# A change to a kernel

A Trainium2 kernel in Tile for eight cores. Each change is traced through the code before it is run; then its result is given, and at the end why.

## The inputs

From the reference program:

~~~python
kernel_name = 'mk_seq_preln_d1_jaxref_r8_029e04'
~~~

The reference program's inputs, by name, type and shape, before any split over the cores:

~~~text
L0_attn_hidden_states: bfloat16 [2, 2048, 128]
L0_attn_qkv_w: bfloat16 [3072, 128]
L0_attn_z_w: bfloat16 [1024, 128]
L0_attn_b_w: bfloat16 [8, 128]
L0_attn_a_w: bfloat16 [8, 128]
L0_attn_conv_w: bfloat16 [3072, 1, 4]
L0_attn_dt_bias: bfloat16 [8]
L0_attn_A_log: bfloat16 [8]
L0_attn_norm_w: bfloat16 [128]
L0_attn_out_w: bfloat16 [128, 1024]
L0_ffn_W_router: bfloat16 [128, 8]
L0_ffn_b_router: bfloat16 [8]
L0_ffn_W1: bfloat16 [8, 128, 512]
L0_ffn_b1: bfloat16 [8, 512]
L0_ffn_W2: bfloat16 [8, 512, 128]
L0_ffn_b2: bfloat16 [8, 128]
~~~

## The kernel

This version passes the check below.

~~~python
from concourse import mybir
import concourse.bass as bass
BF = mybir.dt.bfloat16
F32 = mybir.dt.float32
ACT = mybir.ActivationFunctionType
ALU = mybir.AluOpType
AX = mybir.AxisListType
GROUPS = [list(range(8))]
P = 128
DELTA = 0.08
TT_BIAS = 0
OT_BIAS = 0.8
MOE_PRIO = (0.0, -14.47, 3.29, -9.22)
FFN_PRIO = (3.11, 1.04, -1.04, 7.58)
INV_PRIO = (10.26, 0.0, 0.0, 0.0)
CHAIN_PRIO = (-5.6, -2.67, 0.25, 3.18)
OUT_PRIO = -5.25
PREP_PRIO = (1.92, 1.92, 1.92, 1.92)
PREPB_PRIO = (-24.89, -0.83, -11.37, -4.61)
CP_BIAS = 0.1
DELTA = 0.08
TT_BIAS = 0.2
OT_BIAS = 0
MOE_PRIO = (-2.83, -2.94, 4.36, 16.68)
FFN_PRIO = (3.11, 1.04, 7.09, 7.58)
INV_PRIO = (10.26, 0.0, 0.0, 0.0)
CHAIN_PRIO = (-5.6, -2.67, 0.25, 3.18)
OUT_PRIO = -5.25
PREP_PRIO = (1.92, 1.92, 1.92, 9.65)
PREPB_PRIO = (-20.19, 0.74, -12.94, -5.84)
CP_BIAS = 0
DELTA = 0.0
TT_BIAS = 0.2
OT_BIAS = 0
MOE_PRIO = (-1.15, -2.94, 4.36, -16.42)
FFN_PRIO = (3.11, 1.04, 7.09, 7.58)
INV_PRIO = (10.26, 0.0, 0.0, 0.0)
CHAIN_PRIO = (-5.6, -2.67, 0.25, 3.18)
OUT_PRIO = -5.25
PREP_PRIO = (1.92, 1.92, 1.92, 9.65)
PREPB_PRIO = (-20.19, 0.74, -12.94, -5.84)
CP_BIAS = 0
ACT_E = (0, 4, 5, 6, 7)
SWP = 0
BLW = 1.0
PLANS = 1
SPLIT_E = (0, 3, 4, 6)
PL_BIAS = 0.6
def input_shard_spec():
    m = ("core_a", "core_b", "hbm")
    return {
        "L0_attn_hidden_states": ("core_a", ("core_b", "hbm"), None),
        "L0_attn_z_w": (m, None),
        "L0_attn_b_w": (m, None),
        "L0_attn_a_w": (m, None),
        "L0_attn_dt_bias": (m,),
        "L0_attn_A_log": (m,),
    }
class Lazy:
    def __init__(self, fn, root=None):
        self._fn, self._v, self._done, self._root = fn, None, False, root or self
        self._w = self._r = 0.0
        self._writer, self._readers = None, []
        self._bank = None
    def get(self):
        if not self._done:
            self._v, self._done = self._fn(), True
        return self._v
    def __getitem__(self, i):
        return Lazy(lambda: self.get()[i], self._root)
    def __getattr__(self, n):
        if n.startswith("_"):
            raise AttributeError(n)
        return lambda *a, **k: Lazy(lambda: getattr(self.get(), n)(*a, **k), self._root)
def val(x):
    return x.get() if isinstance(x, Lazy) else x
class Op:
    def __init__(self, choices, fn, outs, ins):
        self.choices, self.fns = choices, [fn]
        self.outs = {id(o._root): o._root for o in outs if isinstance(o, Lazy)}
        self.ins = {id(o._root): o._root for o in ins if isinstance(o, Lazy)}
class Task:
    def __init__(self, gen, prio, t):
        self.gen, self.prio, self.t, self.flag, self.ops, self.last, self.done = gen, prio, t, None, [], {}, False
        self.key, self.n, self.prev, self.after = None, 0, None, []
        self.tl = t
class Sched:
    NB = 6
    SLOTS, REFILL = 2.03, 3.65
    TICK, T0, COLS, SLOW = 3.413, 0.54, 3500, 1.62
    def tick(self, b):
        return int((b - self.T0) // self.TICK)
    def rate(self, b):
        i = self.tick(b)
        return 1.0 if self.dry or i < 1 or self.cols.get(i - 1, 0) >= self.COLS else self.SLOW
    def fetch(self, b, c, n):
        self.slot += n
        if self.slot >= 256:
            self.slot -= 256
            self.blk = max(self.blk + self.REFILL, b + c * (1 - self.slot / n))
    def __init__(self, nc):
        self.nc, self.nalloc, self.filling = nc, 0, True
        self.level, self.dry, self.known = {}, False, []
        self.reset()
    def reset(self):
        self.eng = dict(PE=0.0, ACT=0.0, DVE=0.0, Pool=0.0, DMA=0.0)
        self.flags, self.tasks, self.cur, self.order, self.setter = {}, [], None, [], {}
        self.free, self.now, self.mode = [0.0] * self.NB, 0.0, 128
        self.cols = {}
        self.slot, self.blk = 137.0, -9.0
        for z in self.known:
            z._w = z._r = 0.0
            z._writer, z._readers = None, []
    def plan(self):
        self.dry = True
        self.run()
        self.dry = False
        tail = {}
        for o in reversed(self.order):
            v = tail.get(id(o), 0.0) + (min(c[1] for c in o.choices) if o.choices else 0.0)
            self.level[o.key] = max(v, tail.get(("n", id(o)), 0.0))
            v = self.level[o.key]
            for q, lat in o.preds:
                tail[id(q)] = max(tail.get(id(q), 0.0), v + lat)
            if o.before is not None:
                tail[("n", id(o.before))] = max(tail.get(("n", id(o.before)), 0.0), v)
        self.reset()
    def tile(self, pool, *a, **k):
        z = Lazy(lambda: pool.tile(*a, **k))
        if self.cur is None:
            self.known.append(z)
        return z
    def psum(self, shape, dtype):
        if self.cur is None:
            self.nalloc += 1
            i = self.nalloc % self.NB
            return self.psp.tile(shape, dtype, name=f"ps{i}", tag=f"ps{i}")
        z = Lazy(None)
        z._fn = lambda: self.psp.tile(shape, dtype, name=f"ps{z._bank}", tag=f"ps{z._bank}")
        z._bank = -1
        return z
    def rec(self, choices, fn, outs, ins, merge=False):
        ops = self.cur.ops
        if merge and ops and ops[-1].merge == merge:
            o = ops[-1]
            o.choices = [("PE", o.choices[0][1] + choices[0][1])]
            n = Op(choices, fn, outs, ins)
            o.fns += n.fns
            o.outs.update(n.outs)
            o.ins.update(n.ins)
        else:
            o = Op(choices, fn, outs, ins)
            o.merge = merge
            ops.append(o)
    def cut(self):
        if self.cur.ops and self.cur.ops[-1].merge:
            self.cur.ops[-1].merge = -self.cur.ops[-1].merge
    def mm(self, out, lhsT, rhs, start=True, stop=True, n=128):
        self.rec([("PE", max(0.03, n / 1950.0))], lambda e: self.nc.tensor.matmul(val(out), lhsT=val(lhsT), rhs=val(rhs), start=start, stop=stop),
                 [out], [lhsT, rhs], 128)
    def mt(self, out, lhsT, rhs, r, c, start=True, stop=True, n=64):
        self.rec([("PE", 0.0075 * n / 64)], lambda e: self.nc.tensor.matmul(val(out), lhsT=val(lhsT), rhs=val(rhs), start=start, stop=stop, tile_position=(64 * r, 64 * c)),
                 [out], [lhsT, rhs], 64)
    def tr(self, out, in_, ident, n=128):
        self.rec([("PE", max(0.03, n / 1950.0))], lambda e: self.nc.tensor.transpose(val(out), val(in_), val(ident)), [out], [in_], 128)
    def copy(self, out, in_, n, neg=False):
        def fn(e):
            if e == "ACT":
                if neg:
                    return self.nc.scalar.activation(val(out), val(in_), ACT.Copy, scale=-1.0)
                return self.nc.scalar.copy(val(out), val(in_))
            if neg:
                return self.nc.vector.tensor_scalar(val(out), val(in_), -1.0, None, ALU.mult)
            return self.nc.vector.tensor_copy(val(out), val(in_))
        self.rec([("ACT", 0.06 + n * 0.83e-3), ("DVE", 0.07 + n * 1.04e-3, CP_BIAS)], fn, [out], [in_])
    def relu(self, out, in_, n):
        def fn(e):
            if e == "ACT":
                return self.nc.scalar.activation(val(out), val(in_), ACT.Relu)
            return self.nc.vector.tensor_scalar(val(out), val(in_), 0.0, None, ALU.max)
        self.rec([("ACT", 0.06 + n * 0.83e-3), ("DVE", 0.07 + n * 1.04e-3, CP_BIAS)], fn, [out], [in_])
    def act(self, c, out, in_, f, **k):
        outs = [out] + [k[x] for x in ("accum_out",) if x in k]
        self.rec([("ACT", c)], lambda e: self.nc.scalar.activation(val(out), val(in_), f, **{x: val(y) for x, y in k.items()}),
                 outs, [in_] + list(k.values()))
    def _proxy(self, e, c):
        sched = self
        class R:
            def __getattr__(self, name):
                def call(*a, **k):
                    outs = [k["out"]] if "out" in k else [a[0]]
                    ins = list(a[0 if "out" in k else 1:]) + [v for x, v in k.items() if x != "out"]
                    eng = sched.nc.vector if e == "DVE" else sched.nc.gpsimd
                    sched.rec([(e, c)], lambda _: getattr(eng, name)(*[val(x) for x in a], **{x: val(y) for x, y in k.items()}), outs, ins)
                return call
        return R()
    def dve(self, c):
        return self._proxy("DVE", c)
    def pool(self, c):
        return self._proxy("Pool", c)
    def tt(self, out, a, b, op, n):
        self.rec([("Pool", 0.06 + n * 1.9e-3), ("DVE", 0.54, TT_BIAS)],
                 lambda e: (self.nc.gpsimd if e == "Pool" else self.nc.vector).tensor_tensor(val(out), val(a), val(b), op), [out], [a, b])
    def flex(self, cd, cq, name, *a, **k):
        self.rec([("DVE", cd), ("Pool", cq, PL_BIAS)],
                 lambda e: getattr(self.nc.gpsimd if e == "Pool" else self.nc.vector, name)(*[val(x) for x in a], **{x: val(y) for x, y in k.items()}),
                 [a[0]], list(a[1:]))
    def call(self, c, lat, fn, outs, ins):
        self.rec([("Pool", c)], lambda e: fn(), outs, ins)
        self.cur.ops[-1].lat = lat
    def set(self, flag):
        self.rec([], lambda e: None, [], [])
        self.cur.ops[-1].flag = flag
    def spawn(self, gen, prio=0.0, at=0.0, key=None):
        t = Task(gen, prio, max(self.now, at))
        t.key = key
        self.tasks.append(t)
    def refill(self, t):
        while not t.ops and not t.done:
            if t.flag is not None:
                if t.flag not in self.flags:
                    return
                t.t = max(t.t, self.flags[t.flag])
                if self.dry and self.setter[t.flag] is not None:
                    t.after.append(self.setter[t.flag])
                t.flag = None
            self.cur = t
            try:
                r = next(t.gen)
                t.flag = r[0] if isinstance(r, tuple) else r if isinstance(r, str) else None
            except StopIteration:
                t.done = True
            t.last = {}
            for o in t.ops:
                o.key = (t.key, t.n)
                t.n += 1
            for i, o in enumerate(t.ops):
                for z in (*o.outs.values(), *o.ins.values()):
                    if z._bank is not None:
                        t.last[id(z)] = o
        if t.done and not t.ops:
            self.tasks.remove(t)
    def start(self, t, o):
        s = t.t
        for z in o.ins.values():
            s = max(s, z._w)
        nb = 0
        for z in o.outs.values():
            s = max(s, z._w if z._bank is None or z._bank >= 0 else 0.0, z._r)
            nb += z._bank == -1
        if nb:
            fr = sorted(f for f in self.free)
            s = max(s, fr[nb - 1])
        best = None
        for e, c, *bias in o.choices:
            sw = 0.12 if e == "PE" and abs(o.merge) != self.mode else 0.0
            b = max(s, self.eng[e]) + sw
            if e == "PE":
                c *= self.rate(b)
                n = self.SLOTS * len(o.fns)
                if self.slot + n > 256:
                    c = max(c, self.blk + self.REFILL - b + c * (self.slot + n - 256) / n)
            k = b + c + sum(bias)
            if best is None or k < bk:
                best, bk = (b, e, c), k
        return best or (max(s, t.tl), None, 0.0)
    def fill(self, until, mode):
        gap = until - self.eng["PE"]
        sw = 0.12 * (self.mode != 128) + 0.12 * (mode != 128)
        i = self.tick(self.eng["PE"])
        have = self.cols.get(i, 0) - self.COLS * (until - self.T0 - i * self.TICK) / self.TICK
        if not self.filling or gap < (0.45 if have > 300 else 0.25) + sw:
            return
        i = min(range(self.NB), key=lambda i: self.free[i])
        if self.free[i] > self.eng["PE"]:
            return
        z = self.psp.tile([P, 512], F32, name=f"ps{i}", tag=f"ps{i}")
        n, at = int((gap - sw - 0.04) * 1900 / self.rate(self.eng["PE"])), self.eng["PE"]
        while n >= 128:
            m = min(n // 128 * 128, 512)
            n -= m
            self.fetch(at, m / 1950, 2)
            self.tc.keep_in_program_order(self.nc.tensor.matmul(z[:, 0:m], lhsT=self.wu[:, 0:P], rhs=self.wu[:, 0:m], start=True, stop=True))
            k = self.tick(at)
            self.cols[k] = self.cols.get(k, 0) + m
            at += m / 1900 * self.rate(at)
        self.mode = 128
    def run(self):
        while self.tasks:
            for t in list(self.tasks):
                self.refill(t)
            cand = [(self.start(t, t.ops[0]), t) for t in self.tasks if t.ops]
            if not cand:
                break
            def at(x):
                return x[0][0] + (SWP if x[0][1] == "PE" and abs(x[1].ops[0].merge) != self.mode else 0.0)
            first = min(map(at, cand))
            (b, e, c), t = max((x for x in cand if at(x) <= first + DELTA), key=lambda x: (x[1].prio + BLW * self.level.get(x[1].ops[0].key, 0.0), -x[0][0]))
            o = t.ops.pop(0)
            assert b < 1e8, "psum"
            fin = b + c
            self.now = b
            if self.dry:
                self.order.append(o)
                o.before, t.prev = t.prev, o
                o.preds, t.after = [(q, 0.0) for q in t.after], []
                for z in o.ins.values():
                    if z._writer is not None:
                        o.preds.append((z._writer, 0.2 if z._bank is not None else 0.1))
                for z in o.outs.values():
                    o.preds += [(q, 0.1) for q in z._readers]
                for z in o.ins.values():
                    z._readers.append(o)
                for z in o.outs.values():
                    z._writer, z._readers = o, []
            if e is None:
                self.flags[o.flag] = b
                self.setter[o.flag] = o.before if self.dry else None
                continue
            for z in (*o.outs.values(), *o.ins.values()):
                if z._bank == -1:
                    z._bank = min(range(self.NB), key=lambda i: self.free[i])
                    self.free[z._bank] = 1e9
            if e == "PE" and not self.dry:
                r = self.rate(b)
                self.fill(b, abs(o.merge))
                c *= self.rate(b) / r
                fin = c + b
                i = self.tick(b)
                w = sum(x[1] for x in o.choices) * (1950 if abs(o.merge) == 128 else 4267)
                f = min(1.0, ((i + 1) * self.TICK + self.T0 - b) / max(c, 1e-6))
                self.cols[i] = self.cols.get(i, 0) + w * f
                self.cols[i + 1] = self.cols.get(i + 1, 0) + w * (1 - f)
            self.cur = t
            self.eng[e] = fin
            if hasattr(o, "lat"):
                self.eng["DMA"] = max(self.eng["DMA"] + 2.0, fin + 2.7)
            if e == "PE":
                self.fetch(b, min(c, sum(x[1] for x in o.choices)), self.SLOTS * len(o.fns))
                self.mode = abs(o.merge)
            lat = getattr(o, "lat", 0.2 if e == "PE" else 0.1)
            t.tl = fin + lat
            for fn in o.fns if not self.dry else ():
                ins = fn(e)
                if e != "DMA" and ins is not None:
                    self.tc.keep_in_program_order(ins)
                    print("MM", ins.ins.name, e, round(b, 3), round(c, 3), t.gen.__name__)
            for z in o.ins.values():
                z._r = max(z._r, fin + 0.1)
            for z in o.outs.values():
                z._w = max(z._w, fin + lat)
            for z in (*o.outs.values(), *o.ins.values()):
                if z._bank is not None and z._bank >= 0 and t.last.get(id(z)) is o:
                    self.free[z._bank] = fin + 0.1
        assert not self.tasks
def kernel(tc, ins, outs):
    nc = tc.nc
    x_d = ins["L0_attn_hidden_states"]
    out = outs[0]
    sc = Sched(nc)
    with tc.sbuf_pool(name="c", bufs=1) as cp, tc.sbuf_pool(name="w", bufs=2) as wp, tc.sbuf_pool(name="v", bufs=1) as vp, \
         tc.psum_pool(name="ps", bufs=1) as psp, \
         tc.psum_pool(name="pc", bufs=1) as pc:
        sc.psp, sc.tc = psp, tc
        xln = vp.tile([P, 8, P], BF, name="ev1")
        xl, xn = xln[:, 0:4], xln[:, 4:8]
        nc.sync.dma_start(out=xl, in_=x_d[0].rearrange("(c t) d -> t c d", t=P))
        pid = nc.gpsimd.partition_id()
        wq = cp.tile([P, 3, P], BF, name="wq")
        nc.gpsimd.dma_start(out=wq[:], in_=ins["L0_attn_qkv_w"].rearrange("(j h c) d -> h c j d", j=3, h=8)[bass.ds(pid, 1)].rearrange("a c j d -> (a c) j d"))
        cw = cp.tile([P, 3, 4], BF, name="cw")
        nc.gpsimd.dma_start(out=cw[:], in_=ins["L0_attn_conv_w"].rearrange("(j h c) o k -> h c j (o k)", j=3, h=8)[bass.ds(pid, 1)].rearrange("a c j k -> (a c) j k"))
        wz = cp.tile([P, P], BF, name="wz")
        nc.scalar.dma_start(out=wz[:], in_=ins["L0_attn_z_w"][:, :])
        wba = cp.tile([P, 2], BF, name="wba")
        nc.scalar.dma_start(out=wba[:, 0:1], in_=ins["L0_attn_b_w"].rearrange("o d -> d o"))
        nc.scalar.dma_start(out=wba[:, 1:2], in_=ins["L0_attn_a_w"].rearrange("o d -> d o"))
        dta = cp.tile([P, 2], BF, name="dta")
        nc.scalar.dma_start(out=dta[:, 0:1], in_=ins["L0_attn_dt_bias"][:].partition_broadcast(P))
        nc.scalar.dma_start(out=dta[:, 1:2], in_=ins["L0_attn_A_log"][:].partition_broadcast(P))
        xr = vp.tile([P, 8, P], BF, name="ev0")[0:64]
        nc.sync.dma_start(out=xr, in_=x_d[0].rearrange("(t s) d -> t s d", s=8))
        ones = cp.tile([P, P], BF, name="ones")
        nc.vector.memset(ones[:], 1.0)
        def sel(name, op, pat, cm, base=0, parts=P):
            t = cp.tile([parts, P], BF, name=name)
            nc.gpsimd.affine_select(out=t[:], in_=ones[0:parts], pattern=[[pat, P]], compare_op=op, fill=0.0, base=base, channel_multiplier=cm)
            return t
        ident = sel("ident", ALU.is_equal, 1, -1)
        mU = sel("mU", ALU.is_ge, 1, -1)
        mL = sel("mL", ALU.is_gt, -1, 1)
        E1 = sel("E1", ALU.is_equal, 1, -1, base=-64)
        mh = cp.tile([P, 8], F32, name="mh")
        nc.vector.memset(mh[:], -0.5)
        wu = cp.tile([P, 512], BF, name="wu")
        nc.vector.memset(wu[:], 0.0)
        sc.wu = wu
        pw = sc.psum([P, 512], F32)
        pin = tc.keep_in_program_order
        def warm(n):
            for _ in range(n):
                pin(nc.tensor.matmul(pw[:], lhsT=wu[:, 0:P], rhs=wu[:], start=True, stop=True))
        pz = sc.psum([P, 4, P], BF)
        pin(nc.tensor.transpose(pz[:, 0], wz[:], ident[:]))
        warm(3)
        with tc.high_priority():
            st = wp.tile([P, 4, 6], F32, name="st")
            mv = wp.tile([P, 4, 2], F32, name="mv")
            for c in range(4):
                nc.vector.bn_stats(st[:, c], xl[:, c])
            for c in range(4):
                nc.vector.bn_aggr(mv[:, c], st[:, c])
            rs = wp.tile([P, 4], F32, name="rs")
            nc.vector.tensor_scalar(rs[:], mv[:, :, 1], 1e-5, None, ALU.add)
            nc.gpsimd.tensor_tensor(rs[:], rs[:], mh[:, 0:4], ALU.pow)
            pt = sc.psum([P, 4, P], BF)
            for c in range(4):
                nc.vector.tensor_scalar(xn[:, c], xl[:, c], mv[:, c, 0:1], rs[:, c:c + 1], ALU.subtract, ALU.mult)
                pin(nc.tensor.transpose(pt[:, c], xn[:, c], ident[:]))
            xmine = cp.tile([P, 512], BF, name="xmine")
            nc.scalar.copy(xmine[:].rearrange("h (c t) -> h c t", c=4), pt[:])
        xg = cp.tile([P, 8, 512], BF, name="xg")
        xm = cp.tile([P, 8, P], BF, name="xm")
        nc.gpsimd.memset(xm[64:P], 0.0)
        with tc.collective(replica_groups=GROUPS, shared_outs=[xg[:], xm[0:64]], sems=2) as cc:
            s0, s1 = cc.sems
            inc = cc.remote_dma_broadcast_einops(xg[:], xmine[:], remote_sem=s0, repeat="R p f -> S p R f")
            cc.wait_inc(s0, inc, acquire=[xg[:]])
            inc = cc.remote_dma_broadcast_einops(xm[0:64], xr, remote_sem=s1, rearrange="R t S d -> S t R d")
            cc.wait_inc(s1, inc, acquire=[xm[0:64]])
        cwf = cp.tile([P, 3, 4], F32, name="cwf")
        warm(2)
        pin(nc.vector.tensor_copy(cwf[:], cw[:]))
        wT = cp.tile([P, 3, 4, P], BF, name="wT")
        for j in (1, 0, 2):
            ws = wp.tile([P, 4, P], BF, name="ws")
            for k in range(4):
                pin(nc.vector.tensor_scalar(ws[:, k], wq[:, j], cwf[:, j, k:k + 1], None, ALU.mult))
            pt = sc.psum([P, 4, P], BF)
            for k in range(4):
                pin(nc.tensor.transpose(pt[:, k], ws[:, k], ident[:]))
            pin(nc.scalar.copy(wT[:, j], pt[:]))
        wzT = cp.tile([P, P], BF, name="wzT")
        nc.scalar.copy(wzT[:], pz[:, 0])
        dtf = cp.tile([P, 2], F32, name="dtf")
        pin(nc.vector.tensor_copy(dtf[:, 0:1], dta[:, 0:1]))
        nc.scalar.activation(dtf[:, 1:2], dta[:, 1:2], ACT.Exp)
        xf = xg[:].rearrange("p r f -> p (r f)")
        xp = []
        for b in range(2):
            t = cp.tile([P, 3 + 512], BF, name=f"xp{b}")
            nc.gpsimd.memset(t[:, 0:3], 0.0)
            nc.vector.tensor_copy(t[:, 3:515], xg[:, b * 4])
            xp.append(t)
        wo = cp.tile([P, 8, P], BF, name="wo")
        nc.sync.dma_start(out=wo[:], in_=ins["L0_attn_out_w"].rearrange("o (r v) -> o r v", r=8))
        nw = cp.tile([P, 1], BF, name="nw")
        nc.sync.dma_start(out=nw[:], in_=ins["L0_attn_norm_w"].rearrange("(v o) -> v o", o=1))
        wr = cp.tile([P, 8], BF, name="wr")
        nc.sync.dma_start(out=wr[:], in_=ins["L0_ffn_W_router"][:, :])
        br = cp.tile([P, 8], BF, name="br")
        nc.sync.dma_start(out=br[:], in_=ins["L0_ffn_b_router"][:].partition_broadcast(P))
        w1 = cp.tile([P, 8, 512], BF, name="w1")
        nc.vector.tensor_copy(w1[0:1, 0, 0:1], xm[0:1, 0, 0:1])
        nc.sync.dma_start(out=w1[:], in_=ins["L0_ffn_W1"].rearrange("e d f -> d e f"))
        w2 = cp.tile([P, 8, 4, P], BF, name="w2")
        nc.vector.tensor_copy(w2[0:1, 0, 0, 0:1], xm[0:1, 0, 0:1])
        nc.sync.dma_start(out=w2[:], in_=ins["L0_ffn_W2"].rearrange("e (k f) d -> f e k d", f=P))
        b1r = cp.tile([P, P], BF, name="b1r")
        nc.gpsimd.memset(b1r[32:64], 0.0)
        nc.gpsimd.memset(b1r[64:P], 0.0)
        nc.sync.dma_start(out=b1r[0:32], in_=ins["L0_ffn_b1"].rearrange("e (k f) -> (e k) f", f=P))
        b2 = cp.tile([8, P], BF, name="b2")
        nc.sync.dma_start(out=b2[:], in_=ins["L0_ffn_b2"][:, :])
        warm(6)
        def win(g, k, c=None):
            lo, n = (0, 512) if c is None else (c * P, P)
            if g % 4 == 0:
                return xp[g // 4][:, lo + k:lo + k + n]
            return xf[:, g * 512 - 3 + lo + k:g * 512 - 3 + lo + k + n]
        nbeta = cp.tile([P, 8, 4], F32, name="nbeta")
        gbf = cp.tile([P, 8, 4], BF, name="gbf")
        gx = cp.tile([P, 3, 8, 4], F32, name="gx")
        wk = cp.tile([P, 8, 4], F32, name="wk")
        def gates():
            pba = sc.psum([P, 8, 4, 2], F32)
            for g in range(8):
                for c in range(4):
                    sc.mm(pba[:, g, c], win(g, 3, c), wba[:], n=2)
            e1 = sc.tile(cp, [P, 8, 4], F32, name="e1")
            a1 = sc.tile(cp, [P, 8, 4], F32, name="a1")
            a2 = sc.tile(cp, [P, 8, 4], F32, name="a2")
            sc.dve(0.1).tensor_scalar(a1[:], pba[:, :, :, 1], dtf[:, 0:1], None, ALU.add)
            sc.act(0.1, e1[:], pba[:, :, :, 0], ACT.Exp, scale=-1.0)
            sc.dve(0.1).tensor_scalar(a2[:], a1[:], -1.0, None, ALU.mult)
            sc.dve(0.1).tensor_tensor(a2[:], a1[:], a2[:], ALU.min)
            sc.act(0.1, a2[:], a2[:], ACT.Exp)
            sc.act(2.7, a2[:], a2[:], ACT.Ln, bias=1.0)
            sc.dve(0.1).tensor_scalar(e1[:], e1[:], -1.0, -1.0, ALU.mult, ALU.add)
            sc.dve(0.3).reciprocal(nbeta[:], e1[:])
            sc.dve(0.1).scalar_tensor_tensor(a2[:], a1[:], 0.0, a2[:], ALU.max, ALU.add)
            sc.dve(0.1).tensor_scalar(gbf[:], a2[:], dtf[:, 1:2], -1.0, ALU.mult, ALU.mult)
            sc.set("gbf")
            yield
            pg = sc.psum([P, 3, 32], F32)
            for i, l in enumerate((mU, mL, ones)):
                sc.mm(pg[:, i], l[:], gbf[:].rearrange("p g c -> p (g c)"), n=32)
            sc.act(0.2, gx[:].rearrange("p i g c -> p i (g c)"), pg[:], ACT.Exp)
            sc.dve(0.1).tensor_tensor(wk[:], gx[:, 1], nbeta[:], ALU.mult)
            sc.set("gates")
            yield
        D = {(p, b): {} for p in range(4) for b in range(2)}
        def bc(ap):
            return ap[:, :, None].to_broadcast([P, 4, P])
        def prep_a(p, b):
            g = b * 4 + p
            sc.cur.prio = PREP_PRIO[p]
            if p > 1:
                yield f"A{p - 2}{b}"
            d = D[p, b]
            qk = d["qk"] = sc.tile(wp, [P, 4, 2, P], BF, name=f"qk{b}")
            for j, slot in ((1, 0), (0, 1)):
                ps = sc.psum([P, 4, P], F32)
                for k in range(4):
                    sc.mm(ps[:], wT[:, j, k], win(g, k), start=(k == 0), stop=(k == 3), n=512)
                    if k == 1:
                        sc.cut()
                sc.copy(qk[:, :, slot], ps[:], 512)
                yield
            sc.set(f"qk{p}{b}")
            yield "gbf"
            gU = sc.tile(vp, [P, 4, P], BF, name=f"gU{b}")
            sc.pool(0.6).affine_select(out=gU[:], in_=bc(gbf[:, g]), pattern=[[0, 4], [1, P]], compare_op=ALU.is_ge, fill=0.0, base=0, channel_multiplier=-1)
            yield
            psD = sc.psum([P, 4, P], F32)
            sc.mm(psD[:], mL[:], gU[:], n=512)
            Dx = sc.tile(vp, [P, 4, P], BF, name=f"Dx{b}")
            sc.act(0.48, Dx[:], psD[:], ACT.Exp)
            yield
            psb = sc.psum([P, 4, P], F32)
            sc.mm(psb[:], ones[:], gU[:], n=512)
            eb = sc.tile(vp, [P, 4, P], BF, name=f"eb{b}")
            sc.act(0.48, eb[:], psb[:], ACT.Exp)
            yield -1
            Db = sc.tile(vp, [P, 4, P], BF, name=f"Db{b}")
            sc.tt(Db[:], Dx[:], bc(nbeta[:, g]), ALU.mult, 512)
            Dm = sc.tile(vp, [P, 4, 2, P], BF, name=f"Dm{b}")
            for s, op in ((0, ALU.is_gt), (1, ALU.is_ge)):
                sc.pool(0.6).affine_select(out=Dm[:, :, s], in_=Db[:], pattern=[[0, 4], [1, P]], compare_op=op, fill=0.0, base=0, channel_multiplier=-1)
            yield
            MP = d["MP"] = sc.tile(cp, [P, 4, 2, P], BF, name=f"MP{g}")
            for h in range(2):
                pg = sc.psum([P, 2, 2, P], F32)
                for c in range(2):
                    sc.mm(pg[:, c], qk[:, 2 * h + c, 0], qk[:, 2 * h + c], n=256)
                sc.dve(0.6).tensor_tensor(MP[:, 2 * h:2 * h + 2], pg[:], Dm[:, 2 * h:2 * h + 2], ALU.mult)
                yield
            sc.set(f"MP{p}{b}")
            Qe = d["Qe"] = sc.tile(cp, [P, 4, P], BF, name=f"Qe{g}")
            sc.tt(Qe[:], qk[:, :, 1], eb[:], ALU.mult, 512)
            sc.set(f"Qe{p}{b}")
            yield
        def prep_b(p, b):
            g = b * 4 + p
            sc.cur.prio = PREPB_PRIO[p]
            d = D[p, b]
            V = d["V"] = sc.tile(cp, [P, 4, P], BF, name=f"V{g}")
            psv = sc.psum([P, 4, P], F32)
            for c in range(4):
                for k in range(4):
                    sc.mm(psv[:, c], win(g, k, c), wT[:, 2, k], start=(k == 0), stop=(k == 3))
                sc.cut()
            sc.copy(V[:], psv[:], 512, neg=True)
            yield
            psz = sc.psum([P, 4, P], F32)
            for c in range(4):
                sc.mm(psz[:, c], win(g, 3, c), wzT[:])
            th = sc.tile(vp, [P, 4, P], BF, name=f"th{b}")
            sc.act(0.48, th[:], psz[:], ACT.Tanh, scale=0.5)
            zg = d["zg"] = sc.tile(cp, [P, 4, P], BF, name=f"zg{g}")
            sc.dve(0.6).scalar_tensor_tensor(zg[:], th[:], 1.0, psz[:], ALU.add, ALU.mult)
            yield f"qk{p}{b}"
            qk = d["qk"]
            yield "gates"
            if p > 1:
                yield f"W{p - 2}{b}"
            Kt = d["Kt"] = sc.tile(cp, [P, 4, P], BF, name=f"Kt{g}")
            Ke = d["Ke"] = sc.tile(vp, [P, 4, P], BF, name=f"Ke{b}{p % 2}")
            pk = sc.psum([P, 4, P], BF)
            for c in range(4):
                sc.tr(pk[:, c], qk[:, c, 0], ident[:])
            Kc = sc.tile(vp, [P, 4, P], BF, name=f"Kc{b}")
            sc.copy(Kc[:], pk[:], 512)
            sc.tt(Ke[:], Kc[:], bc(gx[:, 0, g]), ALU.mult, 512)
            sc.tt(Kt[:], Kc[:], bc(wk[:, g]), ALU.mult, 512)
            yield
            yield f"Qe{p}{b}"
            sc.set(f"A{p}{b}")
            yield
        Ys = {}
        for p in range(4):
            for b in range(2):
                Y = Ys[p, b] = sc.tile(cp, [P, 4, P], BF, name=f"Y{b * 4 + p}")
                Y.get(); nc.gpsimd.memset(Y[64:P, :, 0:64].get(), 0.0)
        def invert(p, bb):
            for b in (bb,):
                if p > 1:
                    yield f"W{p - 2}{b}"
                yield f"MP{p}{b}", 2
            Nf, T, F, Z = {}, {}, {}, {}
            for b in (bb,):
                MP = D[p, b]["MP"]
                Nf[b] = sc.tile(vp, [P, 4, P], BF, name=f"Nf{b}{p % 2}")
                pn = sc.psum([P, 4, P], BF)
                for c in range(4):
                    sc.tr(pn[:, c], MP[:, c, 0], ident[:])
                sc.copy(Nf[b][:], pn[:], 512)
            yield 4
            for lv in range(6):
                ps = {}
                for b in (bb,):
                    MP = D[p, b]["MP"]
                    for h in range(2):
                        ps[b, h] = sc.psum([P, 2, 3, 64], F32)
                    order = [(s, k, h) for s in range(2) for k in range(2) for h in range(2)]
                    def src(i, s, k, h):
                        H = slice(64 * h, 64 * h + 64)
                        if lv == 0:
                            c = 2 * k + s
                            return MP[H, c, 0, H] if i == 0 else Nf[b][H, c, H] if i == 2 else ident[H, H]
                        return T[b][H, k, s, i]
                    def dst(i, s, k, h):
                        return ps[b, h][64 * k:64 * k + 64, s, i]
                    ido = lambda h: ident[64 * h:64 * h + 64, 64 * h:64 * h + 64]
                    def both(i, k, h, out):
                        H = slice(64 * h, 64 * h + 64)
                        if out:
                            return ps[b, h][64 * k:64 * k + 64, :, i]
                        return MP[H, 2 * k:2 * k + 2, 0, H] if lv == 0 else T[b][H, k, :, i]
                    kh = [(k, h) for k in range(2) for h in range(2)]
                    for s in range(2):
                        qd = [(s, k, h) for k, h in kh]
                        if lv == 0:
                            for o in qd:
                                sc.mt(dst(0, *o), src(2, *o), src(0, *o), o[2], o[1], start=(s == 0), stop=False)
                        elif lv < 4:
                            for o in qd:
                                s_, k, h = o
                                H = slice(64 * h, 64 * h + 64)
                                sc.mt(ps[b, h][64 * k:64 * k + 64, s_, 0:2], src(2, *o), T[b][H, k, s_, 0:2], h, k, start=(s == 0), stop=False, n=128)
                        else:
                            for o in qd:
                                sc.mt(dst(1, *o), src(2, *o), src(1, *o), o[2], o[1], start=(s == 0), stop=False)
                    for k, h in kh:
                        sc.mt(both(1, k, h, True), ido(h), both(0 if lv == 0 else 1, k, h, False), h, k, start=False, stop=False, n=128)
                    if lv == 0:
                        for k, h in kh:
                            sc.mt(both(1, k, h, True), ido(h), ido(h)[:, None, :].to_broadcast([64, 2, 64]), h, k, start=False, stop=False, n=128)
                    for s in range(2):
                        qd = [(s, k, h) for k, h in kh]
                        if lv < 5:
                            for o in qd:
                                sc.mt(dst(2, *o), src(0, *o), src(2, *o), o[2], o[1], start=False, stop=(s == 1))
                        else:
                            for o in qd:
                                sc.mt(dst(0, *o), src(1, *o), src(2, *o), o[2], o[1], start=False, stop=False)
                            for o in qd:
                                sc.mt(dst(0, *o), src(1, *o), ido(o[2]), o[2], o[1], start=False, stop=(s == 1))
                lo, hi = (0, 3) if lv < 4 else (1, 3) if lv == 4 else (0, 2)
                for b in (bb,):
                    Tn = sc.tile(vp, [P, 2, 2, 3, 64], BF, name=f"T{b}{p % 2}{lv % 2}")
                    for h in range(2):
                        sc.copy(Tn[:, h, :, lo:hi], ps[b, h][:, :, lo:hi], 128 * (hi - lo))
                    T[b] = Tn
                yield 4 if lv < 5 else 2
            pz = {}
            for b in (bb,):
                Y = D[p, b]["Y"] = Ys[p, b]
                for h in range(2):
                    H = slice(64 * h, 64 * h + 64)
                    sc.pool(0.35).tensor_copy(Y[H, :, H].rearrange("q (k s) f -> q k s f", k=2), T[b][H, :, :, 1])
                pz[b] = sc.psum([64, 4, 64], F32)
                for c in range(4):
                    sc.mt(pz[b][:, c], Nf[b][64:P, c, 0:64], T[b][64:P, c // 2, c % 2, 1], 1, 0)
            for b in (bb,):
                Z[b] = sc.tile(vp, [64, 4, 64], BF, name=f"Z{b}{p % 2}")
                sc.copy(Z[b][:], pz[b][:], 256)
            yield 2
            for b in (bb,):
                pz[b] = sc.psum([64, 4, 64], F32)
                for c in range(4):
                    sc.mt(pz[b][:, c], T[b][0:64, c // 2, c % 2, 0], Z[b][:, c], 0, 0)
            for b in (bb,):
                sc.copy(Ys[p, b][0:64, :, 64:P], pz[b][:], 256)
            yield
            for b in (bb,):
                if p > 1:
                    yield f"ogr{p - 2}{b}1"
                yield f"A{p}{b}", 2
            for b in (bb,):
                g = b * 4 + p
                d = D[p, b]
                WT = d["WT"] = sc.tile(vp, [P, 4, P], BF, name=f"WT{b}{p % 2}")
                pw = sc.psum([P, 4, P], F32)
                for c in range(4):
                    sc.mm(pw[:, c], d["Ke"][:, c], Ys[p, b][:, c])
                sc.copy(WT[:], pw[:], 512)
                sc.set(f"W{p}{b}")
            yield
        cs = [sc.tile(pc, [P, 4, P], F32, name=f"cs{b}") for b in range(2)]
        def evac_o(b, pend):
            p, c, O, ss, og, zg = pend
            sc.copy(og[:, c], O, 128)
            if c % 2:
                sc.set(f"ogr{p}{b}{c // 2}")
                sc.spawn(gate_out(p, b, c // 2, ss, og), OUT_PRIO, key=f"out{p}{b}{c // 2}")
        def chain(b):
            S = pend = None
            for p in range(4):
                if pend:
                    evac_o(b, pend)
                    pend = None
                sc.cur.prio = CHAIN_PRIO[p]
                if p > 1:
                    yield f"og{p - 2}{b}0"
                    yield f"og{p - 2}{b}1"
                yield f"W{p}{b}", 0
                d = D[p, b]
                g = b * 4 + p
                ss = sc.tile(wp, [P, 4], F32, name=f"ss{b}")
                og = sc.tile(wp, [P, 4, P], BF, name=f"og{b}")
                for c in range(4):
                    O = cs[b][:, 2 + c % 2]
                    un = cs[b][:, 0]
                    sc.mm(un, d["Y"][:, c], d["V"][:, c], start=True, stop=(S is None))
                    if S is not None:
                        sc.mm(un, d["WT"][:, c], S[:], start=False, stop=True)
                    U = sc.tile(wp, [P, P], BF, name=f"U{b}")
                    sc.copy(U[:], un, 128)
                    if pend:
                        evac_o(b, pend)
                        pend = None
                    yield 0
                    last = p == 3 and c == 3
                    if not last:
                        sp = cs[b][:, 1]
                        sc.mm(sp, d["Kt"][:, c], U[:])
                        Sn = sc.tile(wp, [P, P], BF, name=f"S{b}")
                        if S is None:
                            sc.dve(0.2).tensor_copy(Sn[:], sp)
                        else:
                            sc.dve(0.27).scalar_tensor_tensor(Sn[:], S[:], gx[:, 2, g, c:c + 1], sp, ALU.mult, ALU.add)
                    if S is not None:
                        sc.mm(O, d["Qe"][:, c], S[:], start=True, stop=False)
                    sc.mm(O, d["MP"][:, c, 1], U[:], start=(S is None), stop=True)
                    if not last:
                        S = Sn
                    yield 0
                    pend = (p, c, O, ss, og, d["zg"])
            evac_o(b, pend)
            yield
        ogT = [sc.tile(cp, [P, 2, 8, 64], BF, name=f"ogT{p}") for p in range(4)]
        def gate_out(p, b, h, ss, og):
            if p > 0:
                yield f"og{p - 1}{b}{h}"
            yield f"ogr{p}{b}{h}"
            C = slice(2 * h, 2 * h + 2)
            for c in (2 * h, 2 * h + 1):
                sq = sc.tile(wp, [P, P], BF, name=f"sq{b}")
                sc.act(0.29, sq[:], og[:, c], ACT.Square, accum_out=ss[:, c:c + 1])
            rr = sc.tile(vp, [P, 2], F32, name=f"rr{b}{h}")
            sc.pool(0.15).tensor_scalar(rr[:], ss[:, C], 1.0 / 128, 1e-6, ALU.mult, ALU.add)
            sc.pool(0.7).tensor_tensor(rr[:], rr[:], mh[:, 0:2], ALU.pow)
            ot = sc.tile(vp, [P, 2, P], BF, name=f"ot{b}{h}")
            sc.rec([("Pool", 0.63), ("DVE", 0.2, OT_BIAS)], lambda e: (nc.gpsimd if e == "Pool" else nc.vector).tensor_tensor(val(ot[:]), val(og[:, C]), val(D[p, b]["zg"][:, C]), ALU.mult), [ot], [og, D[p, b]["zg"]])
            og2 = sc.tile(vp, [P, 2, P], BF, name=f"og2{b}{h}")
            for c in range(2):
                sc.flex(0.17, 0.58, "tensor_scalar", og2[:, c], ot[:, c], rr[:, c:c + 1], None, ALU.mult)
            pt = sc.psum([P, 2, P], BF)
            for c in range(2):
                sc.tr(pt[:, c], og2[:, c], ident[:])
            sc.copy(ogT[p][:, b, :, 32 * h:32 * h + 32].rearrange("v s q -> v q s"), pt[:].rearrange("v c (q s) -> v (c q) s", s=8), 256)
            sc.set(f"og{p}{b}{h}")
            yield
        nwf = sc.tile(cp, [P, 1], F32, name="nwf")
        woT = sc.tile(cp, [P, 8, P], BF, name="woT")
        nb1 = sc.tile(cp, [P, 32], F32, name="nb1")
        b2c = sc.tile(cp, [8, P], BF, name="b2c")
        def prep2():
            sc.dve(0.1).tensor_scalar(nwf[:], nw[:], 0.5, None, ALU.mult)
            for r0 in range(0, 8, 4):
                pt = sc.psum([P, 4, P], BF)
                for r in range(4):
                    sc.tr(pt[:, r], wo[:, r0 + r], ident[:])
                sc.dve(0.7).tensor_scalar(woT[:, r0:r0 + 4], pt[:], nwf[:, 0:1], None, ALU.mult)
                yield
            b1T = sc.tile(cp, [P, 32], BF, name="b1T")
            pt = sc.psum([P, 4, P], BF)
            sc.tr(pt[:, 0], b1r[:], ident[:])
            sc.act(0.1, b1T[:], pt[:, 0, 0:32], ACT.Copy)
            sc.dve(0.1).tensor_scalar(nb1[:], b1T[:], -1.0, None, ALU.mult)
            b1m = sc.tile(cp, [P, 8, 4, 8], BF, name="b1m")
            sc.pool(0.4).affine_select(out=b1m[:], in_=b1T[:].rearrange("f (e k) -> f e k", e=8)[:, :, :, None].to_broadcast([P, 8, 4, 8]),
                                       pattern=[[1, 8], [0, 4], [-1, 8]], compare_op=ALU.is_equal, fill=0.0, base=0, channel_multiplier=0)
            yield
            pb = sc.psum([8, P], F32)
            es = [e for e in range(8) if e not in ACT_E]
            for e in es:
                for k in range(4):
                    sc.mm(pb[:], b1m[:, e, k], w2[:, e, k], start=(e == es[0] and k == 0), stop=(e == es[-1] and k == 3))
            sc.dve(0.2).tensor_tensor(b2c[:], pb[:], b2[:], ALU.add)
            sc.set("prep2")
            yield
        def moe(p, i, xnT, wts, acc, acc2):
            yield f"xnT{p}"
            if p > 1:
                yield f"moe{p - 2}{i}"
            for e in (i, 4 + i):
                ph = sc.psum([P, 4, P], F32)
                pe_bias = e in ACT_E
                if pe_bias:
                    sc.mm(ph[:], b1r[:], ident[:, 4 * e:4 * e + 4, None].to_broadcast([P, 4, P]), start=True, stop=False, n=512)
                for k in range(4):
                    sc.mm(ph[:, k], w1[:, e, k * P:(k + 1) * P], xnT, start=not pe_bias, stop=(k == 3 or not pe_bias))
                hT = sc.tile(vp, [P, 4, P], BF, name=f"hT{i}{p % 2}")
                if pe_bias:
                    sc.relu(hT[:], ph[:], 512)
                else:
                    sc.dve(0.6).tensor_tensor(hT[:], ph[:], bc(nb1[:, 4 * e:4 * e + 4]), ALU.max)
                yield f"moe{p}"
                py = sc.psum([P, P], F32)
                for k in range(4):
                    sc.mm(py[:], hT[:, k], w2[:, e, k], start=(k == 0), stop=(k == 3))
                if e in SPLIT_E:
                    ye = sc.tile(vp, [P, P], F32, name=f"ye{i}{p % 2}")
                    sc.act(0.25, ye[:], py[:], ACT.Copy, scale=wts[:, e:e + 1])
                    if acc2[1]:
                        sc.pool(0.4).tensor_tensor(acc2[0][:], acc2[0][:], ye[:], ALU.add)
                    else:
                        sc.pool(0.3).tensor_copy(acc2[0][:], ye[:])
                        acc2[1] = True
                else:
                    sc.dve(0.27).scalar_tensor_tensor(acc[:], py[:], wts[:, e:e + 1], acc[:], ALU.mult, ALU.add)
                yield
            sc.set(f"moe{p}{i}")
        def ffn(p):
            yield "prep2"
            for b in range(2):
                yield f"og{p}{b}0"
                yield f"og{p}{b}1"
            rv = sc.tile(cp, [P, 8, 2, 64], BF, name=f"rv{p}")
            def a2a():
                with tc.collective(replica_groups=GROUPS, shared_outs=[rv.get()[:]], sems=1) as cc:
                    (recv,) = cc.sems
                    inc = cc.remote_dma_broadcast_einops(rv.get()[:], ogT[p].get()[:], remote_sem=recv, rearrange="R p b S t -> S p R b t")
                    cc.wait_inc(recv, inc, acquire=[rv.get()[:]])
            sc.call(1.35, 2.4, a2a, [rv], [ogT[p]])
            yield
            pa = sc.psum([P, P], F32)
            for b, E in ((0, ident), (1, E1)):
                sc.mm(pa[:], E[:], xm[:, b * 4 + p], start=(b == 0), stop=False)
            for r in range(8):
                sc.mm(pa[:], rv[:, r].rearrange("v b t -> v (b t)"), woT[:, r], start=False, stop=(r == 7))
            x1 = sc.tile(cp, [P, P], F32, name=f"x1{p}")
            sc.copy(x1[:], pa[:], 128)
            yield
            st = sc.tile(vp, [P, 6], F32, name=f"st2{p}")
            mv = sc.tile(vp, [P, 2], F32, name=f"mv2{p}")
            sc.dve(0.2).bn_stats(st[:], x1[:])
            sc.dve(0.1).bn_aggr(mv[:], st[:])
            rs = sc.tile(vp, [P, 1], F32, name=f"rs2{p}")
            sc.dve(0.1).tensor_scalar(rs[:], mv[:, 1:2], 1e-5, None, ALU.add)
            sc.pool(0.5).tensor_tensor(rs[:], rs[:], mh[:, 0:1], ALU.pow)
            yield
            if p > 1:
                yield f"xnT{p - 2}"
                yield f"xlT{p - 2}"
            xh = sc.tile(vp, [P, 2, P], BF, name=f"xh{p % 2}")
            xf_ = sc.tile(vp, [P, P], F32, name=f"xf{p % 2}")
            sc.dve(0.26).tensor_scalar(xh[:, 0], x1[:], mv[:, 0:1], rs[:, 0:1], ALU.subtract, ALU.mult)
            sc.flex(0.26, 0.77, "tensor_scalar", xf_[:], x1[:], mv[:, 0:1], rs[:, 0:1], ALU.subtract, ALU.mult)
            sc.flex(0.2, 0.4, "tensor_tensor", xh[:, 1], xf_[:], xh[:, 0], ALU.subtract)
            yield
            xnT_ = sc.tile(vp, [P, P], BF, name=f"xnT{p}")
            pt = sc.psum([P, P], BF)
            sc.tr(pt[:], xh[:, 0], ident[:])
            sc.copy(xnT_[:], pt[:], 128)
            xnT = xnT_[:]
            wts = sc.tile(vp, [P, 8], F32, name=f"wts{p}")
            acc = sc.tile(vp, [P, P], F32, name=f"acc{p}")
            acc2 = [sc.tile(vp, [P, P], F32, name=f"accb{p}"), False]
            sc.set(f"xnT{p}")
            for i in range(4):
                sc.spawn(moe(p, i, xnT, wts, acc, acc2), MOE_PRIO[p] - 0.1 * i, key=f"moe{p}{i}")
            xlT = sc.tile(vp, [P, P], BF, name=f"xlT{p}")
            pt = sc.psum([P, P], BF)
            sc.tr(pt[:], xh[:, 1], ident[:])
            sc.copy(xlT[:], pt[:], 128)
            sc.set(f"xlT{p}")
            yield
            pl = sc.psum([P, 8], F32)
            sc.mm(pl[:], xnT, wr[:], start=True, stop=False, n=8)
            sc.mm(pl[:], xlT[:], wr[:], start=False, stop=True, n=8)
            lg = sc.tile(vp, [P, 8], F32, name=f"lg{p}")
            sc.dve(0.08).tensor_tensor(lg[:], pl[:], br[:], ALU.add)
            m8 = sc.tile(vp, [P, 8], F32, name=f"m8{p}")
            sc.dve(0.08).max(m8[:], lg[:])
            nm = sc.tile(vp, [P, 1], F32, name=f"nm{p}")
            sc.dve(0.08).tensor_scalar(nm[:], m8[:, 0:1], -1.0, None, ALU.mult)
            ex = sc.tile(vp, [P, 8], F32, name=f"ex{p}")
            sc.act(0.2, ex[:], lg[:], ACT.Exp, bias=nm[:, 0:1])
            sel_ = sc.tile(vp, [P, 8], F32, name=f"sel{p}")
            sc.dve(0.1).scalar_tensor_tensor(sel_[:], lg[:], m8[:, 1:2], ex[:], ALU.is_ge, ALU.mult)
            sm = sc.tile(vp, [P, 1], F32, name=f"sm{p}")
            sc.dve(0.1).tensor_reduce(sm[:], sel_[:], AX.X, ALU.add)
            sc.dve(0.1).reciprocal(sm[:], sm[:])
            sc.dve(0.1).tensor_scalar(wts[:], sel_[:], sm[:, 0:1], None, ALU.mult)
            wtb = sc.tile(vp, [P, 8], BF, name=f"wtb{p}")
            sc.dve(0.1).tensor_copy(wtb[:], wts[:])
            yield
            wtT = sc.tile(vp, [8, P], BF, name=f"wtT{p}")
            pt = sc.psum([8, P], BF)
            sc.tr(pt[:], wtb[:], ident[:])
            sc.act(0.17, wtT[:], pt[:], ACT.Copy)
            yield
            pb = sc.psum([P, P], F32)
            sc.mm(pb[:], wtT[:], b2c[:])
            sc.dve(0.3).tensor_tensor(acc[:], pb[:], x1[:], ALU.add)
            yield
            yo = sc.tile(cp, [P, P], BF, name=f"yo{p}")
            sc.set(f"moe{p}")
            for i in range(4):
                yield f"moe{p}{i}"
            sc.dve(0.2).tensor_tensor(yo[:], acc[:], acc2[0][:], ALU.add)
            sc.set(f"fin{p}")
            ev = sc.tile(vp, [P, 8, P], BF, name=f"ev{p % 2}")
            def gather():
                with tc.collective(replica_groups=GROUPS, shared_outs=[ev.get()[:]], sems=1) as cc:
                    (recv,) = cc.sems
                    inc = cc.remote_dma_broadcast_einops(ev.get()[:], yo.get()[:], remote_sem=recv, repeat="R p d -> S p R d")
                    cc.wait_inc(recv, inc, acquire=[ev.get()[:]])
                for b in range(2):
                    (nc.scalar if b and p == 3 else nc.sync).dma_start(out=out[b, p * 512:(p + 1) * 512].rearrange("(t r) d -> t r d", r=8), in_=ev.get()[b * 64:(b + 1) * 64])
            sc.call(1.35, 2.4, gather, [ev], [yo])
            yield
        def seq(*gens):
            for ge in gens:
                yield from ge
        def build():
            sc.spawn(gates(), 5.0, key="gates")
            for b in range(2):
                sc.spawn(seq(*[prep_a(p, b) for p in range(4)]), PREP_PRIO[0], key=f"pa{b}")
                sc.spawn(seq(*[prep_b(p, b) for p in range(4)]), PREPB_PRIO[0], key=f"pb{b}")
                sc.spawn(chain(b), CHAIN_PRIO[0], key=f"ch{b}")
                for p in range(4):
                    sc.spawn(invert(p, b), INV_PRIO[p], key=f"inv{p}{b}")
            sc.spawn(prep2(), -1.0, 27.0, key="prep2")
            for p in range(4):
                sc.spawn(ffn(p), FFN_PRIO[p], key=f"ffn{p}")
        for _ in range(PLANS):
            build()
            sc.plan()
        build()
        sc.run()
        print("estimate", sc.eng)
~~~

## The check

Each version is built for the chip and then run in the instruction-level simulator with its race detector on. The run must end, and the outputs must be finite and agree with the reference within bounds. A version can fail by a data race, a semaphore race, a deadlock, NaN or inf, wrong values, a read of memory that it has not written, or a refusal by the build. The simulator fills memory that was never written with NaN and refuses most reads of bytes that still belong to an earlier tile. Tile gives a tile its slot at its first write; tiles of one tag take their slots in the order in which the code first writes them, while other ready work may be reordered; a deadlock over slots is found when the kernel is built.

## Change 1, to the kernel above

~~~diff
--- before.py
+++ after.py
@@ -365,6 +365,13 @@
         xln = vp.tile([P, 8, P], BF, name="ev1")
         xl, xn = xln[:, 0:4], xln[:, 4:8]
         nc.sync.dma_start(out=xl, in_=x_d[0].rearrange("(c t) d -> t c d", t=P))
+        ones = cp.tile([P, P], BF, name="ones")
+        nc.vector.memset(ones[:], 1.0)
+        def sel(name, op, pat, cm, base=0, parts=P):
+            t = cp.tile([parts, P], BF, name=name)
+            nc.gpsimd.affine_select(out=t[:], in_=ones[0:parts], pattern=[[pat, P]], compare_op=op, fill=0.0, base=base, channel_multiplier=cm)
+            return t
+        ident = sel("ident", ALU.is_equal, 1, -1)
         pid = nc.gpsimd.partition_id()
         wq = cp.tile([P, 3, P], BF, name="wq")
         nc.gpsimd.dma_start(out=wq[:], in_=ins["L0_attn_qkv_w"].rearrange("(j h c) d -> h c j d", j=3, h=8)[bass.ds(pid, 1)].rearrange("a c j d -> (a c) j d"))
@@ -380,13 +387,6 @@
         nc.scalar.dma_start(out=dta[:, 1:2], in_=ins["L0_attn_A_log"][:].partition_broadcast(P))
         xr = vp.tile([P, 8, P], BF, name="ev0")[0:64]
         nc.sync.dma_start(out=xr, in_=x_d[0].rearrange("(t s) d -> t s d", s=8))
-        ones = cp.tile([P, P], BF, name="ones")
-        nc.vector.memset(ones[:], 1.0)
-        def sel(name, op, pat, cm, base=0, parts=P):
-            t = cp.tile([parts, P], BF, name=name)
-            nc.gpsimd.affine_select(out=t[:], in_=ones[0:parts], pattern=[[pat, P]], compare_op=op, fill=0.0, base=base, channel_multiplier=cm)
-            return t
-        ident = sel("ident", ALU.is_equal, 1, -1)
         mU = sel("mU", ALU.is_ge, 1, -1)
         mL = sel("mL", ALU.is_gt, -1, 1)
         E1 = sel("E1", ALU.is_equal, 1, -1, base=-64)
@@ -413,18 +413,19 @@
             rs = wp.tile([P, 4], F32, name="rs")
             nc.vector.tensor_scalar(rs[:], mv[:, :, 1], 1e-5, None, ALU.add)
             nc.gpsimd.tensor_tensor(rs[:], rs[:], mh[:, 0:4], ALU.pow)
-            pt = sc.psum([P, 4, P], BF)
-            for c in range(4):
-                nc.vector.tensor_scalar(xn[:, c], xl[:, c], mv[:, c, 0:1], rs[:, c:c + 1], ALU.subtract, ALU.mult)
-                pin(nc.tensor.transpose(pt[:, c], xn[:, c], ident[:]))
-            xmine = cp.tile([P, 512], BF, name="xmine")
-            nc.scalar.copy(xmine[:].rearrange("h (c t) -> h c t", c=4), pt[:])
+            xmine = cp.tile([P, 4, P], BF, name="xmine")
+            for h in range(2):
+                pt = sc.psum([P, 4, P], BF)[:, 2:4] if h else pz[:, 2:4]
+                for c in (2 * h, 2 * h + 1):
+                    nc.vector.tensor_scalar(xn[:, c], xl[:, c], mv[:, c, 0:1], rs[:, c:c + 1], ALU.subtract, ALU.mult)
+                    pin(nc.tensor.transpose(pt[:, c - 2 * h], xn[:, c], ident[:]))
+                nc.scalar.copy(xmine[:, 2 * h:2 * h + 2], pt)
         xg = cp.tile([P, 8, 512], BF, name="xg")
         xm = cp.tile([P, 8, P], BF, name="xm")
         nc.gpsimd.memset(xm[64:P], 0.0)
         with tc.collective(replica_groups=GROUPS, shared_outs=[xg[:], xm[0:64]], sems=2) as cc:
             s0, s1 = cc.sems
-            inc = cc.remote_dma_broadcast_einops(xg[:], xmine[:], remote_sem=s0, repeat="R p f -> S p R f")
+            inc = cc.remote_dma_broadcast_einops(xg[:], xmine[:].rearrange("h c t -> h (c t)"), remote_sem=s0, repeat="R p f -> S p R f")
             cc.wait_inc(s0, inc, acquire=[xg[:]])
             inc = cc.remote_dma_broadcast_einops(xm[0:64], xr, remote_sem=s1, rearrange="R t S d -> S t R d")
             cc.wait_inc(s1, inc, acquire=[xm[0:64]])
~~~

### Trace

1. Hunks in order.
 - Hunk 1 adds `ones`, its `nc.vector.memset`, `sel` and `ident` after the `xl` load and before `pid`. It touches pool `cp`, DVE and Pool.
 - Hunk 2 deletes the same lines after the `xr` load; `mU`, `mL`, `E1` stay there.
 - Hunk 3a makes `xmine` `[P, 4, P]` instead of `[P, 512]`.
 - Hunk 3b splits the normalise-and-transpose loop into two halves. Half 0 writes `pz[:, 2:4]`; half 1 writes `sc.psum([P, 4, P], BF)[:, 2:4]`. Each half has its own `nc.scalar.copy`.
 - Hunk 3c passes `xmine[:].rearrange("h c t -> h (c t)")` to the first broadcast.

2. Names in hunk 1. `sel` reads `cp`, `P`, `BF`, `ones` and `nc`, and its call reads `ALU`. `cp` is opened in the `with` statement above, and `ones` is made two lines earlier. `mU`, `mL` and `E1` call `sel` later, still in scope. `ident` has tag `ident` in a `bufs=1` pool and is created once, as is `ones`. Nothing is left undefined.

3. Does `ident` on the Pool queue ahead of `partition_id` and the two weight loads create a cycle? `affine_select` waits on one thing, the DVE `memset` of `ones`. That memset has no input and no earlier tile under its tag. DVE has nothing blocking before it. The Pool loads of `wq` and `cw` then follow. They start later by a short wait, which is a cost in time only. No cycle forms.

4. PSUM tags, counted by hand. `nalloc` starts at 0 and `NB` is 6. `pw` takes 1, so ps1. `pz` takes 2, so ps2. Half 0 calls no `sc.psum`, because the conditional `sc.psum(...)[:, 2:4] if h else pz[:, 2:4]` evaluates only the chosen arm. Half 1 takes 3, so ps3. The `wT` loop over j = 1, 0, 2 takes 4, 5 and 6, so ps4, ps5 and ps0. The old code gave the single `pt` number 3. Thus the count after the block is the same, and no tag is requested twice before `sc.run()`. With `cs0` and `cs1` in `pc`, there are still 8 banks.

5. Loop by hand. For h = 0, c is 0 then 1, and `pt[:, c - 2 * h]` is `pt[:, 0]` and `pt[:, 1]`, meaning `pz[:, 2]` and `pz[:, 3]`. In bytes those start at 512 and 768 of the bank and end at 1024, which is the tile's end. For h = 1, c is 2 then 3, giving indices 0 and 1 of the new view, which are slots 2 and 3 of ps3. All are inside. The copies write `xmine[:, 0:2]` and `xmine[:, 2:4]`. Source and destination are both `[128, 2, 128]`. Every chunk c lands in `xmine[:, c]`, as before.

6. Legality. Transposes take bf16 in and bf16 out, which is what PSUM holds for a transpose. Runs are 128 elements at unit step on a 4-byte start, so the paired-word writing that the Trainium skill describes for 2-byte transposes ("PSUM — Partial Sum Buffer") puts every element at its own address. ScalarE reads bf16 from PSUM at aligned addresses and writes SBUF. `pt` is now an access pattern rather than a tile; the code already indexes such views, for instance `xn[:, c]` with `xn = xln[:, 4:8]`.

7. Does writing `pz[:, 2:4]` damage `pz[:, 0]`, which holds the transposed `wz` until `nc.scalar.copy(wzT[:], pz[:, 0])`? The three transposes share a bank and all four quadrants. Each clears the bank's written bits as a first matmul does. The same skill page says that only bits are cleared and bytes not written keep their data. It also reports that four transposes packed into one bank are fine because nothing accumulates. No accumulating matmul goes to `pz`: `warm` writes `pw`. So `pz[:, 0]` survives until its copy.

8. Can PE write `pz` while ACT reads it? The text order is: `wz` transpose, two `xn` transposes, `xmine` copy of half 0, and much later the `wzT` copy. The suspicious case is the `wzT` copy, unpinned on ACT and needing only slot 0, being hoisted beside the PE writes of slots 2 and 3. Tile serialises any same-bank pair from two engines within one tensor, so the `wzT` copy waits for the last PE write into `pz`. After half 0's copy, PE writes ps3, another bank, so half 1 does not collide with that read either. No later PE write goes to this tile.

9. Slot life of ps2. `pz` is still released by the `wzT` copy, its last accessor. That copy now depends on the `xn` transposes too. These wait on `xl`, `rs` and `ident`, none of which needs ps2's next tile. The next ps2 tile is first written by scheduled matmuls, pinned after the `xn` transposes on PE. The `wT` ACT copies are pinned, but they need only ps4, ps5 and ps0. Could a pinned ACT instruction sit ahead of the `wzT` copy while waiting on ps2? The chain would need such a wait on PE, and the `wzT` copy is unpinned with its inputs already complete by then, ready to be issued before that consumer. This closes without a cycle.

10. Unwritten reads. `pz[:, 1]` and slots 0 and 1 of ps3 are never written, and nothing reads them. Half 0's copy reads exactly slots 2 and 3 of `pz`; half 1's reads exactly slots 2 and 3 of ps3. `xmine` is filled in all four slots by the two copies.

11. The broadcast. `xmine` occupies 4 × 128 × 2 = 1024 bytes per partition, as before. The merge of c and t is contiguous, so the operand is `[128, 512]` and matches `p f` in `repeat="R p f -> S p R f"`. Token order is c·128 + t, the same as the old rearranged write. The read depends on both ACT copies through the tile's access history. Semaphores `s0` and `s1`, their waits and the acquires are unchanged.

12. DVE and PE neighbours. Each `xn[:, c]` is written by DVE and then read by PE, and Tile orders the cross-engine pair. The four pinned transposes keep the PE order c = 0, 1, 2, 3. The half 0 copy can start before c = 2 is transposed, and it reads another bank.

13. Weighing. No fault was found. The riskiest new access is the sharing of `pz` between the `wz` transpose and half 0. It is closed by the disjoint slots 0 and 2:4, by data surviving a bit clear, and by the same-bank serialisation around `nc.scalar.copy(wzT[:], pz[:, 0])`. The remaining risk is in the unseen broadcast helper's treatment of the merged view. The forecast is that the version passes.

Verdict before the run: it passes the check (chance of passing: 94 in 100).

### Result

The version passed the check.

## Why change 1 passed

A near version deadlocked:

~~~text
concourse.bass_interp.DeadlockException: Deadlock detected!
Tile ps1_215 (needed by I-216, InstMatmult from kernel.py::442) is waiting for a slot of tag 'ps1' (without tag= or offset=, a tile's tag is its name) of pool 'ps' (bufs=1); all of that tag's slots are held by ps1_141.
If the tiles on a line above must be live at the same time, raise bufs= for their tag or give some of them another tag.
Core 0, ins I-217, InstMatmult from kernel.py::442 deadlocked waiting for instruction I-216, InstMatmult from kernel.py::442 to start in instruction I-217
[cut]
~~~

From that version to this one:

~~~diff
--- before.py
+++ after.py
@@ -416,9 +416,9 @@
             xmine = cp.tile([P, 4, P], BF, name="xmine")
             for h in range(2):
-                pt = sc.psum([P, 4, P], BF)
+                pt = sc.psum([P, 4, P], BF)[:, 2:4] if h else pz[:, 2:4]
                 for c in (2 * h, 2 * h + 1):
                     nc.vector.tensor_scalar(xn[:, c], xl[:, c], mv[:, c, 0:1], rs[:, c:c + 1], ALU.subtract, ALU.mult)
-                    pin(nc.tensor.transpose(pt[:, c], xn[:, c], ident[:]))
-                nc.scalar.copy(xmine[:, 2 * h:2 * h + 2], pt[:, 2 * h:2 * h + 2])
+                    pin(nc.tensor.transpose(pt[:, c - 2 * h], xn[:, c], ident[:]))
+                nc.scalar.copy(xmine[:, 2 * h:2 * h + 2], pt)
         xg = cp.tile([P, 8, 512], BF, name="xg")
         xm = cp.tile([P, 8, P], BF, name="xm")
~~~

The fragile place is the PSUM tag rotation in `sc.psum`: `i = self.nalloc % self.NB`, with `NB = 6`, one slot per tag. `pw` is the first request and sits on ps1. It stays live until the last `warm(6)`, whose matmuls are pinned after the pinned transposes of the `wT` loop.

In the near version each half asked for a tile. The requests ran `pw` 1, `pz` 2, halves 3 and 4, `wT` tiles 5, 6 and 7; 7 % 6 is 1. The third `wT` tile therefore wanted ps1 while `pw` held it. The message says just this: `ps1_215`, needed by I-216, waits on `ps1_141`, which is `pw`, the only earlier request for ps1. Its release needs `warm(6)`, and that cannot pass the waiting transpose on PE.

Here `if h else pz[:, 2:4]` makes half 0 borrow free columns of `pz`. Only half 1 makes a request, so the `wT` tiles get 4, 5 and 6: ps4, ps5 and ps0. The unchanged kernel's single `pt` gave the same count.

The deciding rule is in the code, with the message: a sole slot cannot be refilled while its holder has pinned work later on the same engine. The borrowing is safe because slots 0 and 2:4 are disjoint, because, per the Trainium skill's PSUM page, a transpose clears bits, not the bytes it leaves unwritten, and because Tile serialises same-bank accesses from two engines within one tensor.

On a chip. No chip run of this version is shown, and a pass in the simulator leaves that open.

The trace in hindsight. The forecast was right. Step 4 decided it: its count of ps1, ps2, ps3, then ps4, ps5, ps0 recounts correctly, and "no tag is requested twice before `sc.run()`" is exactly what the near version broke.

Step 4 did not say why a repeat of ps1 would be fatal, namely that `warm(6)` keeps `pw` live past the loop. Step 13 ranked the `pz` sharing as the riskiest access, although the rotation count had no request to spare.

Step 13 left the unseen broadcast helper's treatment of the merged view open; the pass settles that for the simulator. Step 9 argued the ps2 release partly from likely scheduling; this build found no cycle there.

To carry over. When a change adds or removes a request to a rotating set of one-slot PSUM tags, recount every later request modulo the ring, and check that none returns to a tag whose holder still has pinned work later on the same engine.
